# A change to a kernel

A Trainium2 kernel in raw Bass. Each change is traced through the code before it is run; then its result is given, and at the end why.

## The inputs

From the reference program:

~~~python
kernel_name = 'mk_flamingo_gated_d1_seqx_r8_9b323c'
~~~

The reference program's inputs, by name, type and shape:

~~~text
x: float32 [32, 64, 128]
ctx_1024: float32 [32, 64, 128]
mask_BxS2_bk0: bool [32, 64]
g_xattn: float32 [1]
g_ffn: float32 [1]
L0_xattn_g1: float32 [128]
L0_xattn_b1: float32 [128]
L0_xattn_g2: float32 [128]
L0_xattn_b2: float32 [128]
L0_xattn_Wq: float32 [128, 1024]
L0_xattn_Wkv: float32 [128, 2048]
L0_xattn_Wout: float32 [1024, 128]
L0_ffn_gate_w: float32 [8, 128]
L0_ffn_wi_gate: float32 [8, 512, 128]
L0_ffn_wi_up: float32 [8, 512, 128]
L0_ffn_wo: float32 [8, 128, 512]
~~~

## The kernel

This version passes the check below. Parts that the changes do not touch are left out, as marked.

~~~python
from contextlib import ExitStack
import concourse.bass as bass
from concourse import mybir
F32 = mybir.dt.float32
F32R = mybir.dt.float32r
BF16 = mybir.dt.bfloat16
U32 = mybir.dt.uint32
I32 = mybir.dt.int32
U8 = mybir.dt.uint8
ALU = mybir.AluOpType
ACT = mybir.ActivationFunctionType
AX_X = mybir.AxisListType.X
P = 128
B, S, D = 32, 64, 128
HEADS, DH = 16, 64
EPS = 1e-5
E, F = 8, 512
TOP_K = 2
N = B * S
CAP = max(int(N / E * 1.25), 1)
ROWS = TOP_K * CAP
SLOTS = E * ROWS
SCALE = 1.0 / float(DH) ** 0.5
MASKED = 1e30
GB = 4
NG = B // GB
HALVES = 2 * GB
PAIRS = 4
GT = GB * S
# ... lines 30 to 32 left out
FC = F // P
SC = ROWS // P
NT = N // P
HEADS_OF_SLOT = {2: (0, 3), 3: (3, 6), 4: (6, 9), 5: (9, 12), 6: (12, 14), 7: (14, 16)}
assert ROWS % P == 0 and CAP <= 512 and NG % 2 == 0
def flamingo_block(nc, x, ctx_in, mask, g_xattn, g_ffn, g1, b1, g2, b2, Wq, Wkv, Wout,
                   gate_w, wi_gate, wi_up, wo, out):
    with ExitStack() as ctx:
        def sb(name, shape, dt=F32, scope=ctx):
            return scope.enter_context(nc.sbuf_tensor(name, shape, dt))
        def bank(name):
            return ctx.enter_context(nc.psum_tensor(name, [P, 512], F32))
        def sem(name):
            return ctx.enter_context(nc.semaphore(name))
# ... lines 47 to 49 left out
        y_tokens = nc.dram_tensor("y_tokens", (TOP_K * N, D), F32).ap()
        x1_tokens = nc.dram_tensor("x1_tokens", (N, D), F32).ap()
        ident = sb("ident", [P, P])
        before = sb("before", [P, P], BF16)
# ... lines 54 to 67 left out
        A = sb("A", [P, 2, HEADS, D], F32R)
        Bw = sb("Bw", [P, 2, HEADS, D], F32R)
        tok = sb("tok", [P, 2, GB, D])
        X = sb("X", [P, 2, 2, GB, D], F32R)
        XT = sb("XT", [P, 2, 2, GB, P], F32R)
# ... lines 73 to 76 left out
        mask_u8 = sb("mask_u8", [1, 2, GT], U8)
        mask_g = sb("mask_g", [1, 2, GB, S], BF16)
# ... lines 79 to 109 left out
        wts_all = sb("wts_all", [P, NT, TOP_K])
        row_i = sb("row_i", [P, 2, SC], U32)
        with ExitStack() as first:
            wq_sb = sb("wq_sb", [P, HEADS * DH], F32, first)
            wkv_sb = sb("wkv_sb", [P, 2 * HEADS * DH], F32, first)
            wout_sb = sb("wout_sb", [P, HEADS // 2, D], F32, first)
            gate_sb = sb("gate_sb", [E, D], F32, first)
            w_t = sb("w_t", [P, 3 * HEADS // 2, P], F32, first)
            empty = sb("empty", [P, SC, ROW], F32, first)
        with ExitStack() as second:
# ... lines 120 to 133 stand in the diff
            part = sb("part", [P, NT, D], F32, fourth)
            final = sb("final", [P, NT, D], F32, fourth)
        sc_bank = [bank("sc0"), bank("sc1")]
        tr_bank = bank("tr")
        px_bank = bank("pxb")
        q_bank = [bank("q0"), bank("q1")]
        y_bank = bank("yb")
        r_bank = bank("rb")
        setup_banks = [sc_bank[0], sc_bank[1], tr_bank, px_bank, q_bank[0], q_bank[1]]
        in_qkv, in_wout, in_affine, in_small = sem("in_qkv"), sem("in_wout"), sem("in_affine"), sem("in_small")
        in_tok = [sem("in_tok0"), sem("in_tok1")]
        in_resid = [sem("in_resid0"), sem("in_resid1")]
        empty_ready, slots_empty = sem("empty_ready"), sem("slots_empty")
        const_step, consts = sem("const_step"), sem("consts")
        gate_copied, tanh_done = sem("gate_copied"), sem("tanh_done")
        wt_done, wt_copied = sem("wt_done"), sem("wt_copied")
        ab_done, ab_hi, ab_lo = sem("ab_done"), sem("ab_hi"), sem("ab_lo")
        gate_done = sem("gate_done")
        stats_step, rstd_step = sem("stats_step"), sem("rstd_step")
        normed_done, scaled_done, tok_done = sem("normed_done"), sem("scaled_done"), sem("tok_done")
        X_hi, X_lo = sem("X_hi"), sem("X_lo")
        xt_done, xt_hi, xt_lo = sem("xt_done"), sem("xt_hi"), sem("xt_lo")
        q_done, q_hi, q_lo = sem("q_done"), sem("q_hi"), sem("q_lo")
        mask_ready = sem("mask_ready")
        s_done, max_done, exp_done = sem("s_done"), sem("max_done"), sem("exp_done")
        recip_done, norm_done = sem("recip_done"), sem("norm_done")
        tr_done, tr_hi, tr_lo = sem("tr_done"), sem("tr_hi"), sem("tr_lo")
        px_done, px_hi, px_lo = sem("px_done"), sem("px_hi"), sem("px_lo")
        y_done, y_copied, yt_done = sem("y_done"), sem("y_copied"), sem("yt_done")
        x1_done, t_stats_step, t_rstd_step = sem("x1_done"), sem("t_stats_step"), sem("t_rstd_step")
        xn_done, xnt_done, xnt_copied = sem("xn_done"), sem("xnt_done"), sem("xnt_copied")
        logits_done, route_step, place_step = sem("logits_done"), sem("route_step"), sem("place_step")
        gap_done, ratio_done, wts_done = sem("gap_done"), sem("ratio_done"), sem("wts_done")
        onehot_done, pos_done, counts_step = sem("onehot_done"), sem("pos_done"), sem("counts_step")
        slot_done = sem("slot_done")
        x1_stored, in_x1, wts_kept = [sem("x1_stored0"), sem("x1_stored1")], sem("in_x1"), sem("wts_kept")
# ... lines 170 to 180 stand in the diff
        def apart(eng):
            eng.sem_inc(waits_met, 1)
        def schedule(eng, body):
            body(0, 0, False, False, True, True)
            body(1, 1, True, False, True, True)
            with eng.Fori(1, NG // 2 - 1) as it:
                body(it * 2, 0, True, True, True, True)
                body(it * 2 + 1, 1, True, True, True, True)
# ... lines 189 to 202 stand in the diff
        def _(sp):
            def load_tok(n, p):
                sp.dma_start(tok[0:S, p], ctx_in[n * GB:(n + 1) * GB].rearrange("b s d -> s b d")).then_inc(in_tok[p], 16)
                sp.dma_start(tok[S:P, p], x[n * GB:(n + 1) * GB].rearrange("b s d -> s b d")).then_inc(in_tok[p], 16)
                sp.dma_start(mask_u8[:, p], mask[n * GB:(n + 1) * GB].rearrange("b s -> (b s)").unsqueeze(0)
                             ).then_inc(in_tok[p], 16)
            def load_resid(n, p):
                sp.dma_start(x1[:, p], x_flat[n * GT:(n + 1) * GT, :].rearrange("(c p) d -> p c d", p=P)
                             ).then_inc(in_resid[p], 16)
            sp.dma_start(wq_sb[:], Wq).then_inc(in_qkv, 16)
            load_tok(0, 0)
            sp.dma_start(wkv_sb[:], Wkv).then_inc(in_qkv, 16)
            sp.dma_start(wout_sb[:], Wout.rearrange("(c p) e -> p c e", p=P)).then_inc(in_wout, 16)
# ... lines 216 to 218 left out
            sp.wait_ge(empty_ready, 2)
            for e in range(E):
                sp.dma_start(x_slots[e * ROWS:(e + 1) * ROWS, :].rearrange("(c p) d -> p c d", p=P),
                             empty[:]).then_inc(slots_empty, 16)
            for c in range(TOP_K * NT // 4):
                sp.dma_start(y_tokens[c * 512:(c + 1) * 512, :].rearrange("(c p) d -> p c d", p=P),
                             empty[:, 0:4, 0:D]).then_inc(slots_empty, 16)
# ... lines 226 to 231 stand in the diff
                sp.dma_start(x1_tokens[n * GT:(n + 1) * GT, :].rearrange("(c p) d -> p c d", p=P), x1[:, p]
                             ).then_inc(x1_stored[p], 16)
            for n in range(2, NG):
                p = n % 2
                store_x1(n - 2, p)
# ... lines 237 to 242 stand in the diff
                load_resid(n, p)
                sp.wait_ge(scattered[p], n // 2 * 16 * TC * TOP_K)
                sp.sem_inc(xn_free, 1)
            def load_expert(e, p):
                for j, w in enumerate((wi_gate, wi_up)):
                    sp.dma_start(ew[:, p, j], w[bass.ds(e, 1)].rearrange("o (c p) d -> p (o c) d", p=P)
                                 ).then_inc(in_ew[p], 16)
                sp.dma_start(ew[:, p, 2], wo[bass.ds(e, 1)].rearrange("o d (c f) -> d (o c) f", c=FC)
                             ).then_inc(in_ew[p], 16)
            def load_inputs(e, p):
                sp.dma_start(xe[:, p], x_slots[bass.ds(e * ROWS, ROWS), :].rearrange("(c p) d -> p c d", p=P)
                             ).then_inc(in_xe[p], 16)
            sp.wait_ge(s_done, LAST)
# ... lines 256 to 259 left out
            for p in range(2):
                sp.wait_ge(scattered[p], 16 * TOP_K * NT // 2)
            load_inputs(0, 0)
            load_inputs(1, 1)
            for p in range(2):
# ... lines 265 to 274 stand in the diff
                next_expert(it * 2 + 1, 1)
            sp.wait_ge(y_sent, 16 * SC * E)
            for r in range(4):
                for k in range(TOP_K):
                    row = k * N + r * 512
                    sp.dma_start(y_pick[:, k, 4 * r:4 * r + 4], y_tokens[row:row + 512, :].rearrange(
                        "(c p) d -> p c d", p=P)).then_inc(picked[r], 16)
            for r in range(4):
                sp.wait_ge(final_done, 4 * r + 4)
                sp.dma_start(out_flat[r * 512:(r + 1) * 512, :].rearrange("(c p) d -> p c d", p=P),
                             final[:, 4 * r:4 * r + 4]).then_inc(stored, 16)
            sp.wait_ge(stored, 64)
        @block.gpsimd
        def _(pool):
# ... lines 289 to 292 left out
            for s in (wts_kept, counts_step, y_copied):
                pool.sem_inc(s, 1)
            pool.sem_inc(xn_free, 2)
# ... lines 296 to 320 left out
            const(pool.affine_select(out=row_offset[:], in_=row_offset[:], compare_op=ALU.is_gt, fill=float(N),
                                     base=CAP, pattern=[[-P, SC]], channel_multiplier=-1))
# ... lines 323 to 326 left out
            pool.sem_inc(consts, 1)
            def ln_rstd(n):
                pool.wait_ge(stats_step, n * 2 * GB + 2 * GB)
                apart(pool)
                pool.tensor_scalar(var_adj[:], moments[:, :, 1], var_scale[:, 0:1], var_eps[:, 0:1],
# ... lines 332 to 362 stand in the diff
            def normalise(u, i):
                pool.wait_ge(recip_done, u + 1)
                pool.tensor_tensor(probs[:, i % 2], probs[:, i % 2],
                                   rsums[:, i % 2].unsqueeze(2).broadcast_to((P, PAIRS, P)), ALU.mult
                                   ).then_inc(norm_done, 1)
            def token_rstd(n):
                pool.wait_ge(t_stats_step, n * 2 * TC + 2 * TC)
                apart(pool)
# ... lines 371 to 373 left out
            def number_tokens(n, p):
                pool.wait_ge(xn_free, n + 1)
                apart(pool)
                pool.tensor_copy(xn[:, p, :, D], token_f[:, bass.ds(n * TC, TC)]).then_inc(xn_done, 1)
            def count_tokens(n):
# ... lines 379 to 385 left out
                pool.tensor_copy(wts_all[:, bass.ds(n * TC, TC), :], wts_g[:]).then_inc(wts_kept, 1)
            def scatter(n, p, k):
# ... lines 388 to 390 left out
                for c in range(TC):
                    i = TOP_K * c + k
                    pool.indirect_dma_start(x_slots, bass.IndirectOffsetOnAxis(slot[:, p, i:i + 1], 0),
                                            xn[:, p, c], None, bounds_check=SLOTS - 1, oob_is_err=False
                                            ).then_inc(scattered[p], 16)
            pool.wait_ge(slots_empty, 16 * (E + TOP_K * NT // 4))
            def group(g, p, y, tail, ln, more):
                for i in range(HALVES):
                    normalise(g * HALVES + i, i)
                    if tail and i == 0:
                        token_rstd(g - 2)
                        number_tokens(g - 2, p)
# ... lines 403 to 412 stand in the diff
                        scatter(g - 2, p, 0)
                    if tail and i == 7:
                        scatter(g - 2, p, 1)
            schedule(pool, group)
            for n in (NG - 2, NG - 1):
                token_rstd(n)
                number_tokens(n, n % 2)
# ... lines 420 to 441 stand in the diff
            act.dma_start(gains[:, 1:2], g_ffn.partition_broadcast(P)).then_inc(in_small, 16)
            act.dma_start(gate_sb[:], gate_w).then_inc(in_small, 16)
            act.wait_ge(in_small, 48)
            act.activation(tanhs[:], gains[:], ACT.Tanh).then_inc(tanh_done, 1)
            for k in range(6):
                act.wait_ge(wt_done, k + 1)
                act.copy(flat(w_t[:, 4 * k:4 * k + 4]), setup_banks[k][:]).then_inc(wt_copied, 1)
# ... lines 449 to 454 stand in the diff
                h0 = 8 * (k % 4 // 2) + k % 2
                dst = (A if k < 4 else Bw)[:, 0, h0:h0 + 7:2]
                act.activation(dst, setup_banks[k % 6][:].rearrange("p (h d) -> p h d", h=4), ACT.Copy,
                               scale=SCALE if k < 4 else 1.0).then_inc(ab_hi, 1)
            for k in range(8):
                ab_round(k)
            xt_round(1, 1, y_bank)
            def q_round(n, p, k):
                act.wait_ge(q_done, n * 8 + k + 1)
                act.copy(q[:, p, 0, :, 2 * k:2 * k + 2, :].rearrange("p b h s -> p h b s"),
                         q_bank[k % 2][:].rearrange("p (h b s) -> p h b s", h=2, b=GB)).then_inc(q_hi, 1)
# ... lines 466 to 476 left out
            def probs_round(v, i, early):
                act.wait_ge(tr_done, v + 1)
                if not early:
                    act.wait_ge(px_done, v - 1)
                act.copy(probs_t[:, i % 2, 0], tr_bank[:]).then_inc(tr_hi, 1)
            def px_round(v, p, i):
                b, hf = divmod(i, 2)
                act.wait_ge(px_done, v + 1)
                act.copy(flat(px[:, p, 0, b, 8 * hf:8 * hf + 8]), px_bank[:]).then_inc(px_hi, 1)
            def copy_y(n):
                act.wait_ge(y_done, n + 1)
                act.copy(flat(yt[:]), y_bank[:, 0:GT]).then_inc(y_copied, 1)
            def copy_xnt(n):
                act.wait_ge(xnt_done, n + 1)
                act.copy(flat(xn_t[:]), r_bank[:, 0:GT]).then_inc(xnt_copied, 1)
# ... lines 492 to 494 left out
            act.wait_ge(slots_empty, 16 * (E + TOP_K * NT // 4))
            def group(g, p, y, tail, ln, more):
                start = isinstance(g, int) and g == 0
                for i in range(HALVES):
                    u = g * HALVES + i
# ... lines 500 to 505 stand in the diff
                        probs_round(u - 1, (i - 1) % 2, start and i < 3)
                    if tail and i == 2:
                        copy_xnt(g - 2)
                    if tail and i == 4:
                        gate_ratio(g - 2)
                    if y and i == 7:
                        copy_y(g - 1)
                    if ln and i == 7:
                        xt_round(g + 2, p, r_bank)
            schedule(act, group)
# ... lines 516 to 552 stand in the diff
                for t, (a, b) in enumerate(((0, 0), (0, 1), (1, 0))):
                    mm = pe.matmul(o, w(a), v(b), start=start and t == 0, stop=stop and t == 2, **kw)
                return mm
            pe.wait_ge(consts, 1)
            pe.wait_ge(in_qkv, 32)
            for k in range(6):
                for j in range(4):
                    c = 4 * k + j
                    src = wq_sb[:, c * P:(c + 1) * P] if c < 8 else wkv_sb[:, (c - 8) * P:(c - 7) * P]
                    mm = pe.transpose(setup_banks[k][:, j * P:(j + 1) * P], src, ident[:])
                mm.then_inc(wt_done, 1)
            def transpose_tok(n, p, dst):
                pe.wait_ge(tok_done, n + 1)
                for b in range(GB):
                    mm = pe.transpose(dst[:, b * P:(b + 1) * P], tok[:, p, b], ident[:])
                mm.then_inc(xt_done, 1)
            transpose_tok(0, 0, r_bank)
            pe.wait_ge(in_small, 48)
            pe.transpose(y_bank[:, 0:E], gate_sb[:], ident[0:E, 0:E]).then_inc(gate_done, 1)
            pe.wait_ge(in_wout, 16)
            pe.wait_ge(wt_copied, 6)
            for k in range(8):
                if k >= 6:
                    pe.wait_ge(ab_lo, k - 5)
                for j in range(4):
# ... lines 578 to 583 left out
                    mm = pe.matmul(setup_banks[k % 6][:, j * P:(j + 1) * P], lhs, rhs, start=True, stop=True)
                mm.then_inc(ab_done, 1)
            def project(n, p, k, fresh=False):
                if not fresh:
                    pe.wait_ge(q_lo, n * 8 + k - 1)
                for h in (2 * k, 2 * k + 1):
                    mm = product(q_bank[k % 2][:, (h % 2) * GT:(h % 2 + 1) * GT], lambda a: A[:, a, h],
                                 lambda b: XT[:, p, b, :, S:P], GT)
                mm.then_inc(q_done, 1)
# ... lines 593 to 598 left out
            def scores(g, p, u, i, early):
                b, hf = divmod(i, 2)
                if i == 0:
                    pe.wait_ge(q_lo, g * 8 + 8)
                    pe.wait_ge(mask_ready, g + 1)
# ... lines 604 to 608 left out
                for j in range(PAIRS):
                    h = 2 * (PAIRS * hf + j)
                    mm = product(s[:, j], lambda a: flat(q[:, p, a, b, h:h + 2]), lambda c: XT[:, p, c, b], P,
                                 start=False, stop=j == PAIRS - 1, skip_group_check=True)
                mm.then_inc(s_done, 1)
            def transpose_probs(v, i, early):
                pe.wait_ge(norm_done, v + 1)
                if not early:
                    pe.wait_ge(tr_lo, v)
                for j in range(PAIRS):
                    mm = pe.transpose(tr_bank[:, j * P:(j + 1) * P], probs[:, i % 2, j], ident[:])
                mm.then_inc(tr_done, 1)
            def mix(v, p, i, early):
                pe.wait_ge(tr_lo, v + 1)
# ... lines 623 to 626 left out
                product(px_bank[:], lambda a: X[:, p, a, i // 2], lambda b: probs_t[:, i % 2, b], 512
                        ).then_inc(px_done, 1)
            mix_group = [0]
            def out_heads(n, p, h0, h1):
                if h0 == 0:
                    pe.wait_ge(px_lo, n * HALVES + HALVES)
                    pe.wait_ge(y_copied, n + 1)
                for h in range(h0, h1):
                    mm = product(y_bank[:, 0:GT], lambda a: Bw[:, a, h], lambda b: px[:, p, b, :, h], GT,
                                 start=h == 0, stop=h == HEADS - 1)
                if h1 == HEADS:
                    mm.then_inc(y_done, 1)
            def transpose_y(n):
                pe.wait_ge(y_copied, n + 2)
                for c in range(TC):
                    mm = pe.transpose(r_bank[:, c * P:(c + 1) * P], yt[:, c], ident[:])
                mm.then_inc(yt_done, 1)
            def transpose_xn(n, p):
                pe.wait_ge(xn_done, n * (TC + 1) + TC + 1)
                for c in range(TC):
                    mm = pe.transpose(r_bank[:, c * P:(c + 1) * P], xn[:, p, c, 0:D], ident[:])
                mm.then_inc(xnt_done, 1)
            def route_logits(n):
                pe.wait_ge(xnt_copied, n + 1)
                for c in range(TC):
                    mm = pe.matmul(r_bank[:, c * E:(c + 1) * E], xn_t[:, c], gate_t[:], start=True, stop=True)
                mm.then_inc(logits_done, 1)
            def positions(n):
                pe.wait_ge(onehot_done, n + 1)
                pe.wait_ge(counts_step, n * TC + 1)
                for c in range(TC):
# ... lines 658 to 662 left out
                    mm = pe.matmul(o, ones[:], counts[:], start=False, stop=True)
                mm.then_inc(pos_done, 1)
            def group(g, p, y, tail, ln, more):
                start = isinstance(g, int) and g == 0
                for i in range(HALVES):
# ... lines 668 to 690 left out
                    if not (start and i < 2):
                        mix(u - 2, p if i >= 2 else 1 - p, (i - 2) % HALVES, start and i == 2)
# ... lines 693 to 696 left out
            mix(LAST - 2, 1, HALVES - 2, False)
            transpose_probs(LAST - 1, 1, False)
            transpose_xn(NG - 2, 0)
            mix(LAST - 1, 1, HALVES - 1, False)
# ... lines 701 to 773 stand in the diff
                dve.wait_ge(in_tok[p], loads * 48)
                for b in range(GB):
                    dve.bn_stats(stats[:, b], tok[:, p, b]).then_inc(stats_step, 1)
                dve.wait_ge(stats_step, n * 2 * GB + GB)
                if not isinstance(n, int):
                    apart(dve)
                for b in range(GB):
                    dve.bn_aggr(moments[:, b], stats[:, b]).then_inc(stats_step, 1)
            def ln_normalise(n, p):
                dve.wait_ge(rstd_step, n * 2 + 2)
                for b in range(GB):
                    ins = dve.tensor_scalar(tok[:, p, b], tok[:, p, b], moments[:, b, 0:1], rstd[:, b:b + 1],
                                            ALU.subtract, ALU.mult)
                ins.then_inc(normed_done, 1)
            def rest(out_lo, full, hi, wait_for, value, done, scale=None):
                dve.wait_ge(wait_for, value)
                if scale is None:
                    dve.tensor_tensor(out_lo, full, hi.bitcast(F32), ALU.subtract).then_inc(done, 1)
                else:
                    dve.scalar_tensor_tensor(out_lo, full, scale, hi.bitcast(F32), ALU.mult, ALU.subtract
# ... lines 794 to 801 stand in the diff
            dve.tensor_copy(gate_t[:], y_bank[:, 0:E]).then_inc(gate_copied, 1)
            xt_rest(0, 0, r_bank)
            for k in range(8):
                dst = A if k < 4 else Bw
                h0 = 8 * (k % 4 // 2) + k % 2
                rest(dst[:, 1, h0:h0 + 7:2], setup_banks[k % 6][:].rearrange("p (h d) -> p h d", h=4),
                     dst[:, 0, h0:h0 + 7:2], ab_hi, k + 1, ab_lo, SCALE if k < 4 else None)
            xt_rest(1, 1, y_bank)
# ... lines 810 to 834 left out
            def residual(n, p, nh):
                dve.wait_ge(yt_done, n + 1)
                dve.wait_ge(in_resid[p], nh * 16 + 16)
                dve.scalar_tensor_tensor(flat(x1[:, p]), r_bank[:, 0:GT], tanhs[:, 0:1], flat(x1[:, p]),
                                         ALU.mult, ALU.add).then_inc(x1_done, 1)
# ... lines 840 to 846 left out
            def token_norm(n, p):
                dve.wait_ge(t_rstd_step, n * 2 + 2)
                dve.wait_ge(xn_free, n + 1)
                for c in range(TC):
                    dve.tensor_scalar(xn[:, p, c, 0:D], x1[:, p, c], t_moments[:, c, 0:1], t_rstd[:, c:c + 1],
                                      ALU.subtract, ALU.mult).then_inc(xn_done, 1)
            ROUTE = 6
            def route(n):
# ... lines 855 to 864 left out
                dve.tensor_tensor(gap[:], top[:, :, 1], top[:, :, 0], ALU.subtract).then_inc(gap_done, 1)
# ... lines 866 to 873 left out
            def place(n, p):
# ... lines 875 to 893 left out
                dve.tensor_scalar(wts_g[:], wts[:], tanhs[:, 1:2], None, ALU.mult).then_inc(wts_done, 1)
# ... lines 895 to 898 left out
            def group(g, p, y, tail, ln, more):
                start = isinstance(g, int) and g == 0
                gh = g // 2 if isinstance(g, int) else half[0]
                for i in range(HALVES):
# ... lines 903 to 906 left out
                    if not (start and i < 2):
                        px_rest(u - 2, p if i >= 2 else 1 - p, (i - 2) % HALVES)
                    if not (not more and i == 7):
                        row_max(u + 1, i + 1, start and i < 1)
                    if not (start and i < 1):
                        probs_rest(u - 1, i - 1)
                    if tail and i == 0:
                        residual(g - 2, p, gh - 1)
                    if tail and i == 1:
# ... lines 916 to 921 stand in the diff
                        ln_normalise(g + 2, p)
                    if tail and i == 6:
                        place(g - 2, p)
                    if ln and i == 7:
                        xt_rest(g + 2, p, r_bank)
# ... lines 927 to 929 left out
            with dve.Fori(1, NG // 2 - 1) as it:
                half[0] = it
                group(it * 2, 0, True, True, True, True)
                group(it * 2 + 1, 1, True, True, True, True)
            group(NG - 2, 0, True, True, False, True)
            group(NG - 1, 1, True, True, False, False)
            residual(NG - 2, 0, NG // 2 - 1)
            px_rest(LAST - 2, 1, HALVES - 2)
            probs_rest(LAST - 1, 1)
            token_norm(NG - 2, 0)
# ... lines 940 to 979 stand in the diff
                dve.wait_ge(picked[r], 16 * TOP_K)
                for c in range(4 * r, 4 * r + 4):
                    dve.scalar_tensor_tensor(part[:, c], y_pick[:, 0, c], wts_all[:, c, 0:1], x1_all[:, c],
                                             ALU.mult, ALU.add).then_inc(part_done, 1)
                dve.wait_ge(part_done, 4 * r + 4)
                for c in range(4 * r, 4 * r + 4):
                    dve.scalar_tensor_tensor(final[:, c], y_pick[:, 1, c], wts_all[:, c, 1:2], part[:, c],
                                             ALU.mult, ALU.add).then_inc(final_done, 1)
# ... lines 988 to 1006 left out
~~~

## The check

Each version is built for the chip and then run in the instruction-level simulator with its race detector on. The run must end, and the outputs must be finite and agree with the reference within bounds. A version can fail by a data race, a semaphore race, a deadlock, NaN or inf, wrong values, a read of memory that it has not written, or a refusal by the build. The simulator fills memory that was never written with NaN and refuses most reads of bytes that still belong to an earlier tile. The race detector takes semaphore waits and drains, with what follows from them, as order. Queue order serves between TensorE's matmuls and transposes, except in the row-tile case below; on another engine it does not order a compute instruction's write after an earlier compute instruction's read, whatever the distance. It also counts as data races, when nothing orders them, two engines on one PSUM bank and 32-partition quadrant, reads included; two matmuls from different row tiles of one tiling mode into one bank and quadrant; and two Pool instructions in which different Q7 cores both read or both write the same 16 partitions, the cores being counted from each operand's start partition. A wait on an engine's compute instruction covers its earlier compute instructions. Most reads of SBUF or PSUM bytes last written under another tensor's name are refused, padding included.

## Change 1, to the kernel above

~~~diff
--- before.py
+++ after.py
@@ -120,14 +120,15 @@
             px = sb("px", [P, 2, 2, GB, HEADS, S], F32R, second)
             q = sb("q", [P, 2, 2, GB, HEADS, S], F32R, second)
         with ExitStack() as third:
-            hid = sb("hid", [P, 2, 2, FC, ROWS], F32R, third)
-            hid_full = sb("hid_full", [P, 2, ROWS], F32, third)
+            hid = sb("hid", [P, TOP_K, 2, FC, CAP], F32R, third)
+            hid_full = sb("hid_full", [P, 4, CAP], F32, third)
+            yet = sb("yet", [P, ROWS], F32, third)
             ye = sb("ye", [P, 2, SC, D], F32, third)
             silu = sb("silu", [P, 2, CAP], F32, third)
             xe_t = sb("xe_t", [P, 2, 2, SC * P], F32R, third)
             xe = sb("xe", [P, 2, SC, ROW], F32, third)
+            ewt = sb("ewt", [P, 2, 3, 2, FC, P], F32R, third)
             ew = sb("ew", [P, 2, 3, FC, P], F32, third)
-            ewt = sb("ewt", [P, 2, 3, 2, FC, P], F32R, third)
             x1_all = sb("x1_all", [P, NT, D], F32, third)
         with ExitStack() as fourth:
             y_pick = sb("y_pick", [P, TOP_K, NT, D], F32, fourth)
@@ -170,11 +171,10 @@
         scattered, xn_free = [sem("scattered0"), sem("scattered1")], sem("xn_free")
         in_ew = [sem("in_ew0"), sem("in_ew1")]
         in_xe = [sem("in_xe0"), sem("in_xe1")]
-        ewt_done, ewt_hi, ewt_lo = sem("ewt_done"), sem("ewt_hi"), sem("ewt_lo")
-        xet_done, xet_hi, xet_lo, rows_done = sem("xet_done"), sem("xet_hi"), sem("xet_lo"), sem("rows_done")
+        turned, turned_hi, turned_lo, rows_done = sem("turned"), sem("turned_hi"), sem("turned_lo"), sem("rows_done")
         gu_done, silu_done, hid_done = sem("gu_done"), sem("silu_done"), sem("hid_done")
         hid_hi, hid_lo = sem("hid_hi"), sem("hid_lo")
-        ye_done, ye_copied, ye_free, y_sent = sem("ye_done"), sem("ye_copied"), sem("ye_free"), sem("y_sent")
+        yet_done, yet_copied, ye_done, ye_copied, ye_free, y_sent = sem("yet_done"), sem("yet_copied"), sem("ye_done"), sem("ye_copied"), sem("ye_free"), sem("y_sent")
         waits_met = sem("waits_met")
         picked = [sem(f"picked{r}") for r in range(4)]
         part_done, final_done, stored = sem("part_done"), sem("final_done"), sem("stored")
@@ -189,14 +189,27 @@
             body(NG - 2, 0, True, True, False, True)
             body(NG - 1, 1, True, True, False, False)
         def experts(eng, body):
-            body(0, 0, True, True)
-            with eng.Fori(0, E // 2 - 1) as it:
-                body(it * 2 + 1, 1, False, True)
-                body(it * 2 + 2, 0, False, True)
-            body(E - 1, 1, False, False)
+            body(0, 0, 1)
+            body(1, 1, 2)
+            with eng.Fori(1, E // 2 - 1) as it:
+                body(it * 2, 0, it + 1)
+                body(it * 2 + 1, 1, it + 2)
+            body(E - 2, 0, E // 2)
+            body(E - 1, 1, None)
+        TURNS = 5
+        TURN_AFTER = {1: 0, 3: 1, 4: 2, 5: 3, 6: 4}
+        UNITS = TOP_K * FC
         def flat(ap):
             names = "abcdef"[:ap.ndim - 1]
             return ap.rearrange(f"p {' '.join(names)} -> p ({' '.join(names)})")
+        def turned_into(part, p, j):
+            if j < 3:
+                return flat(ewt[:, p, j, part])
+            return xe_t[:, p, part, 0:512] if j == 3 else xe_t[:, p, part, 512:ROWS]
+        def turn_bank(e, j):
+            if isinstance(e, int) and e == 0:
+                return (sc_bank[0], sc_bank[1], q_bank[0], r_bank, tr_bank)[j]
+            return r_bank if j % 2 else tr_bank
         LAST = NG * HALVES
         block = ctx.enter_context(nc.Block())
         @block.sync
@@ -226,6 +239,7 @@
             for n in range(2, 5):
                 sp.wait_ge(xt_done, n - 1)
                 sp.wait_ge(X_lo, n - 1)
+                sp.wait_ge(mask_ready, n - 1)
                 load_tok(n, n % 2)
             def store_x1(n, p):
                 sp.wait_ge(x1_done, n + 1)
@@ -237,6 +251,7 @@
                 if n + 3 < NG:
                     sp.wait_ge(xt_done, n + 2)
                     sp.wait_ge(X_lo, n + 2)
+                    sp.wait_ge(mask_ready, n + 2)
                     load_tok(n + 3, 1 - p)
                 sp.wait_ge(x1_stored[p], n // 2 * 16)
                 sp.wait_ge(xn_done, (n - 1) * (TC + 1))
@@ -265,10 +280,9 @@
                 sp.wait_ge(x1_stored[p], NG // 2 * 16)
             sp.dma_start(x1_all[:], x1_tokens.rearrange("(c p) d -> p c d", p=P)).then_inc(in_x1, 16)
             def next_expert(e, p):
-                sp.wait_ge(ewt_done, e * 3 + 3)
+                sp.wait_ge(turned, e * TURNS + TURNS)
                 load_expert(e + 2, p)
                 sp.wait_ge(rows_done, e + 1)
-                sp.wait_ge(xet_done, e * 2 + 2)
                 load_inputs(e + 2, p)
             with sp.Fori(0, E // 2 - 1) as it:
                 next_expert(it * 2, 0)
@@ -332,31 +346,25 @@
                                    ALU.mult, ALU.add).then_inc(rstd_step, 1)
                 pool.wait_ge(rstd_step, n * 2 + 1)
                 pool.tensor_tensor(rstd[:], var_adj[:], minus_half[:], ALU.pow).then_inc(rstd_step, 1)
-            def ln_affine(n, p):
+            def ln_gain(n, p):
                 pool.wait_ge(normed_done, n + 1)
                 pool.tensor_tensor(tok[:, p], tok[:, p], affine[:, 0:1, :].broadcast_to((P, GB, D)),
                                    ALU.mult).then_inc(scaled_done, 1)
+            def ln_shift(n, p):
                 pool.wait_ge(scaled_done, n + 1)
                 pool.tensor_tensor(tok[:, p], tok[:, p], affine[:, 1:2, :].broadcast_to((P, GB, D)),
                                    ALU.add).then_inc(tok_done, 1)
-            def split_tok(n, p, fresh=False):
-                if not fresh:
-                    pool.wait_ge(px_done, (n - 1) * HALVES)
-                pool.wait_ge(tok_done, n + 1)
-                apart(pool)
-                pool.tensor_copy(X[:, p, 0], tok[:, p]).then_inc(X_hi, 1)
+            def split_tok(n, p):
                 pool.wait_ge(X_hi, n + 1)
                 pool.tensor_tensor(X[:, p, 1], tok[:, p], X[:, p, 0].bitcast(F32), ALU.subtract).then_inc(X_lo, 1)
-            def group_mask(n, p):
-                pool.tensor_scalar(mask_g[:, p].rearrange("a b s -> a (b s)"), mask_u8[:, p], MASKED, MASKED,
-                                   ALU.mult, ALU.subtract).then_inc(mask_ready, 1)
             ln_rstd(0)
             pool.wait_ge(in_affine, 4 * 16)
-            ln_affine(0, 0)
+            ln_gain(0, 0)
+            ln_shift(0, 0)
             ln_rstd(1)
-            ln_affine(1, 1)
-            group_mask(0, 0)
-            split_tok(0, 0, fresh=True)
+            ln_gain(1, 1)
+            ln_shift(1, 1)
+            split_tok(0, 0)
             pool.memset(empty[:], 0.0).then_inc(empty_ready, 1)
             pool.wait_ge(empty_ready, 1)
             pool.memset(empty[:, :, D:ROW], EMPTY).then_inc(empty_ready, 1)
@@ -403,10 +411,11 @@
                     if ln and i == 2:
                         ln_rstd(g + 2)
                     if more and i == 3:
-                        group_mask(g + 1, 1 - p)
-                        split_tok(g + 1, 1 - p, fresh=isinstance(g, int) and g == 0)
+                        split_tok(g + 1, 1 - p)
                     if ln and i == 4:
-                        ln_affine(g + 2, p)
+                        ln_gain(g + 2, p)
+                    if ln and i == 5:
+                        ln_shift(g + 2, p)
                     if tail and i == 5:
                         count_tokens(g - 2)
                     if tail and i == 6:
@@ -420,22 +429,36 @@
                 count_tokens(n)
                 scatter(n, n % 2, 0)
                 scatter(n, n % 2, 1)
-            def expert(e, p, first, more):
-                for f in range(FC):
-                    pool.wait_ge(hid_hi, e * FC + f + 1)
-                    pool.tensor_tensor(hid[:, p, 1, f], hid_full[:, f % 2], hid[:, p, 0, f].bitcast(F32),
-                                       ALU.subtract).then_inc(hid_lo, 1)
-                if not first:
-                    pool.wait_ge(y_sent, e * 16 * SC)
-                pool.sem_inc(ye_free, 1)
+            def hidden_rest(e, u):
+                k, f = divmod(u, FC)
+                pool.wait_ge(hid_hi, e * UNITS + u + 1)
+                pool.tensor_tensor(hid[:, k, 1, f], hid_full[:, u % 4], hid[:, k, 0, f].bitcast(F32),
+                                   ALU.subtract).then_inc(hid_lo, 1)
+            def send_rows(e, p, c):
+                pool.indirect_dma_start(y_tokens, bass.IndirectOffsetOnAxis(row_i[:, p, c:c + 1], 0),
+                                        ye[:, p, c], None, bounds_check=TOP_K * N - 1, oob_is_err=False
+                                        ).then_inc(y_sent, 16)
+            def rows_copied(e):
                 pool.wait_ge(rows_done, e + 1)
                 pool.wait_ge(ye_copied, e * 2 + 2)
                 apart(pool)
-                for c in range(SC):
-                    pool.indirect_dma_start(y_tokens, bass.IndirectOffsetOnAxis(row_i[:, p, c:c + 1], 0),
-                                            ye[:, p, c], None, bounds_check=TOP_K * N - 1, oob_is_err=False
-                                            ).then_inc(y_sent, 16)
+            def expert(e, p, number):
+                first = isinstance(e, int) and e == 0
+                if not first:
+                    if not (isinstance(e, int) and e == 1):
+                        pool.wait_ge(y_sent, (e - 1) * 16 * SC)
+                    pool.sem_inc(ye_free, 1)
+                for u in range(UNITS):
+                    hidden_rest(e, u)
+                    if not first and u == FC - 1:
+                        rows_copied(e - 1)
+                    if not first and u >= FC - 1:
+                        send_rows(e - 1, 1 - p, u - FC + 1)
             experts(pool, expert)
+            pool.wait_ge(y_sent, (E - 1) * 16 * SC)
+            rows_copied(E - 1)
+            for c in range(SC):
+                send_rows(E - 1, 1, c)
         @block.scalar
         def _(act):
             act.dma_start(gains[:, 0:1], g_xattn.partition_broadcast(P)).then_inc(in_small, 16)
@@ -449,6 +472,12 @@
             def xt_round(n, p, src):
                 act.wait_ge(xt_done, n + 1)
                 act.copy(flat(XT[:, p, 0]), src[:]).then_inc(xt_hi, 1)
+            def X_round(n, p):
+                if not (isinstance(n, int) and n < 2):
+                    act.wait_ge(px_done, (n - 1) * HALVES)
+                act.wait_ge(tok_done, n + 1)
+                act.copy(X[:, p, 0], tok[:, p]).then_inc(X_hi, 1)
+            X_round(0, 0)
             xt_round(0, 0, r_bank)
             def ab_round(k):
                 act.wait_ge(ab_done, k + 1)
@@ -500,6 +529,8 @@
                     softmax(u, i, start and i < 2)
                     if more:
                         q_round(g + 1, 1 - p, i)
+                    if more and i == 3:
+                        X_round(g + 1, 1 - p)
                     if not (start and i < 2):
                         px_round(u - 2, p if i >= 2 else 1 - p, (i - 2) % HALVES)
                     if not (start and i < 1):
@@ -516,37 +547,45 @@
             px_round(LAST - 2, 1, HALVES - 2)
             probs_round(LAST - 1, 1, False)
             px_round(LAST - 1, 1, HALVES - 1)
-            def weights_round(e, p, j):
-                act.wait_ge(ewt_done, e * 3 + j + 1)
-                act.copy(flat(ewt[:, p, j, 0]), tr_bank[:]).then_inc(ewt_hi, 1)
+            def turn_round(e, p, j):
+                act.wait_ge(turned, e * TURNS + j + 1)
+                dst = turned_into(0, p, j)
+                act.copy(dst, turn_bank(e, j)[:, 0:dst.shape[1]]).then_inc(turned_hi, 1)
             copy_xnt(NG - 2)
             gate_ratio(NG - 2)
             copy_y(NG - 1)
             for j in range(3):
-                weights_round(0, 0, j)
+                turn_round(0, 0, j)
             copy_xnt(NG - 1)
             gate_ratio(NG - 1)
-            def inputs_round(e, p):
-                act.wait_ge(xet_done, e * 2 + 1)
-                act.copy(xe_t[:, p, 0, 0:512], r_bank[:]).then_inc(xet_hi, 1)
-                act.wait_ge(xet_done, e * 2 + 2)
-                act.copy(xe_t[:, p, 0, 512:ROWS], tr_bank[:, 0:ROWS - 512]).then_inc(xet_hi, 1)
-            def hid_round(e, p, f):
-                act.wait_ge(hid_done, e * 2 * FC + 2 * f + 2)
-                act.copy(hid[:, p, 0, f], hid_full[:, f % 2]).then_inc(hid_hi, 1)
-            inputs_round(0, 0)
-            def expert(e, p, first, more):
-                for i in range(2 * FC):
-                    act.wait_ge(gu_done, e * 2 * FC + i + 1)
-                    act.activation(silu[:, i % 2], sc_bank[i % 2][:, 0:CAP], ACT.Silu).then_inc(silu_done, 1)
-                    if i in (2, 4, 6):
-                        hid_round(e, p, i // 2 - 1)
-                        if more:
-                            weights_round(e + 1, 1 - p, i // 2 - 1)
-                hid_round(e, p, FC - 1)
-                if more:
-                    inputs_round(e + 1, 1 - p)
+            turn_round(0, 0, 3)
+            turn_round(0, 0, 4)
+            def hid_round(e, u):
+                k, f = divmod(u, FC)
+                act.wait_ge(hid_done, e * UNITS + u + 1)
+                act.copy(hid[:, k, 0, f], hid_full[:, u % 4]).then_inc(hid_hi, 1)
+            def copy_yet(e, k):
+                act.wait_ge(yet_done, e * TOP_K + k + 1)
+                act.copy(yet[:, k * CAP:(k + 1) * CAP], px_bank[:, 0:CAP]).then_inc(yet_copied, 1)
+            def expert(e, p, number):
+                first = isinstance(e, int) and e == 0
+                for u in range(UNITS):
+                    act.wait_ge(gu_done, e * UNITS + u + 1)
+                    act.activation(silu[:, u % 2], sc_bank[u % 2][:, 0:CAP], ACT.Silu).then_inc(silu_done, 1)
+                    if not (first and u == 0):
+                        if u == 0:
+                            hid_round(e - 1, UNITS - 1)
+                        else:
+                            hid_round(e, u - 1)
+                    if u == 3 and not first:
+                        copy_yet(e - 1, 1)
+                    if u == 6:
+                        copy_yet(e, 0)
+                    if number is not None and u in TURN_AFTER:
+                        turn_round(e + 1, 1 - p, TURN_AFTER[u])
             experts(act, expert)
+            hid_round(E - 1, UNITS - 1)
+            copy_yet(E - 1, 1)
         @block.tensor
         def _(pe):
             def product(o, w, v, n, start=True, stop=True, **kw):
@@ -701,73 +740,72 @@
             route_logits(NG - 2)
             out_heads(NG - 1, 1, 0, HEADS)
             positions(NG - 2)
-            def transpose_weights(e, p, j, loaded):
+            def turn(e, p, j, number):
+                if not (isinstance(e, int) and e == 0):
+                    pe.wait_ge(turned_lo, e * TURNS + j - 1)
                 if j == 0:
-                    pe.wait_ge(in_ew[p], loaded)
-                pe.wait_ge(ewt_lo, e * 3 + j) if not (isinstance(e, int) and e * 3 + j == 0) else pe.wait_ge(tr_lo, LAST)
-                for c in range(FC):
-                    mm = pe.transpose(tr_bank[:, c * P:(c + 1) * P], ew[:, p, j, c], ident[:])
-                mm.then_inc(ewt_done, 1)
-            def transpose_inputs(e, p, loaded):
-                pe.wait_ge(in_xe[p], loaded)
-                pe.wait_ge(ewt_lo, e * 3 + 3)
-                for c in range(SC):
-                    b, o = (r_bank, c) if c < 4 else (tr_bank, 0)
-                    mm = pe.transpose(b[:, o * P:(o + 1) * P], xe[:, p, c, 0:D], ident[:])
-                    if c == 3:
-                        mm.then_inc(xet_done, 1)
-                mm.then_inc(xet_done, 1)
-            transpose_weights(0, 0, 0, 48)
+                    pe.wait_ge(in_ew[p], number * 48)
+                if j == 3:
+                    pe.wait_ge(in_xe[p], number * 16)
+                chunks = (ew[:, p, j, c] for c in range(FC)) if j < 3 else (
+                    xe[:, p, c, 0:D] for c in range((j - 3) * 4, min(SC, (j - 2) * 4)))
+                for c, chunk in enumerate(chunks):
+                    mm = pe.transpose(turn_bank(e, j)[:, c * P:(c + 1) * P], chunk, ident[:])
+                mm.then_inc(turned, 1)
+            turn(0, 0, 0, 1)
             pe.wait_ge(slot_done, NG - 1)
             transpose_y(NG - 1)
-            transpose_weights(0, 0, 1, 48)
+            turn(0, 0, 1, 1)
             transpose_xn(NG - 1, 1)
-            transpose_weights(0, 0, 2, 48)
+            turn(0, 0, 2, 1)
             route_logits(NG - 1)
             positions(NG - 1)
             pe.wait_ge(slot_done, NG)
-            transpose_inputs(0, 0, 16)
-            def expert(e, p, first, more):
-                eh = e // 2 if isinstance(e, int) else expert_half[0]
-                pe.wait_ge(xet_lo, e * 2 + 2)
-                for i in range(2 * FC):
-                    f, k = divmod(i, 2)
-                    if not (first and i < 2):
-                        pe.wait_ge(hid_done, e * 2 * FC + i - 1)
-                    for j, b in enumerate((sc_bank[i % 2], q_bank[i % 2])):
-                        mm = product(b[:, 0:CAP], lambda a: ewt[:, p, j, a, f],
-                                     lambda c: xe_t[:, p, c, k * CAP:(k + 1) * CAP], CAP)
-                    mm.then_inc(gu_done, 1)
-                    if more and i in (1, 3, 5):
-                        transpose_weights(e + 1, 1 - p, i // 2, eh * 48 + 48)
-                if more:
-                    transpose_inputs(e + 1, 1 - p, eh * 16 + 16)
-                pe.wait_ge(hid_lo, (e + 1) * FC)
-                if not first:
+            turn(0, 0, 3, 1)
+            turn(0, 0, 4, 1)
+            def gate_up(e, p, u):
+                k, f = divmod(u, FC)
+                if not (isinstance(e, int) and e == 0 and u < 2):
+                    pe.wait_ge(hid_done, e * UNITS + u - 1)
+                for j, b in enumerate((sc_bank[u % 2], q_bank[u % 2])):
+                    mm = product(b[:, 0:CAP], lambda a: ewt[:, p, j, a, f],
+                                 lambda c: xe_t[:, p, c, k * CAP:(k + 1) * CAP], CAP)
+                mm.then_inc(gu_done, 1)
+            def down(e, p, k):
+                pe.wait_ge(hid_lo, e * UNITS + (k + 1) * FC)
+                if not (isinstance(e, int) and e == 0 and k == 0):
+                    pe.wait_ge(yet_copied, e * TOP_K + k)
+                for f in range(FC):
+                    mm = product(px_bank[:, 0:CAP], lambda a: ewt[:, p, 2, a, f], lambda b: hid[:, k, b, f], CAP,
+                                 start=f == 0, stop=f == FC - 1)
+                mm.then_inc(yet_done, 1)
+            def turn_back(e):
+                pe.wait_ge(yet_copied, e * TOP_K + 2)
+                if not (isinstance(e, int) and e == 0):
                     pe.wait_ge(ye_copied, e * 2)
                 for c in range(SC):
-                    b, o = (y_bank, c) if c < 4 else (px_bank, 0)
-                    for f in range(FC):
-                        mm = product(b[:, o * P:(o + 1) * P], lambda a: hid[:, p, a, f, c * P:(c + 1) * P],
-                                     lambda w: ewt[:, p, 2, w, f], P, start=f == 0, stop=f == FC - 1)
+                    b, o = (y_bank, c) if c < 4 else (px_bank, 3)
+                    mm = pe.transpose(b[:, o * P:(o + 1) * P], yet[:, c * P:(c + 1) * P], ident[:])
                     if c == 3:
                         mm.then_inc(ye_done, 1)
                 mm.then_inc(ye_done, 1)
-            expert_half = [0]
-            def with_half(e, p, first, more):
-                expert_half[0] = half_of(e, p)
-                expert(e, p, first, more)
-            loop = [None]
-            def half_of(e, p):
-                if isinstance(e, int):
-                    return (e + 1) // 2
-                return loop[0] + 1
-            with_half(0, 0, True, True)
-            with pe.Fori(0, E // 2 - 1) as it:
-                loop[0] = it
-                with_half(it * 2 + 1, 1, False, True)
-                with_half(it * 2 + 2, 0, False, True)
-            with_half(E - 1, 1, False, False)
+            def expert(e, p, number):
+                first = isinstance(e, int) and e == 0
+                for u in range(UNITS):
+                    if u == 0:
+                        pe.wait_ge(turned_lo, e * TURNS + TURNS)
+                    gate_up(e, p, u)
+                    if u == 1 and not first:
+                        down(e - 1, 1 - p, 1)
+                    if u == 3 and not first:
+                        turn_back(e - 1)
+                    if u == 5:
+                        down(e, p, 0)
+                    if number is not None and u in TURN_AFTER:
+                        turn(e + 1, 1 - p, TURN_AFTER[u], number)
+            experts(pe, expert)
+            down(E - 1, 1, 1)
+            turn_back(E - 1)
         @block.vector
         def _(dve):
             def ln_stats(n, p, loads):
@@ -794,8 +832,12 @@
                                              ).then_inc(done, 1)
             def xt_rest(n, p, src):
                 rest(flat(XT[:, p, 1]), src[:], flat(XT[:, p, 0]), xt_hi, n + 1, xt_lo)
+            def group_mask(n, p):
+                dve.tensor_scalar(mask_g[:, p].rearrange("a b s -> a (b s)"), mask_u8[:, p], MASKED, MASKED,
+                                  ALU.mult, ALU.subtract).then_inc(mask_ready, 1)
             ln_stats(0, 0, 1)
             ln_normalise(0, 0)
+            group_mask(0, 0)
             ln_stats(1, 1, 1)
             ln_normalise(1, 1)
             dve.wait_ge(gate_done, 1)
@@ -916,6 +958,8 @@
                         token_norm(g - 2, p)
                     if ln and i == 2:
                         ln_stats(g + 2, p, gh + 2)
+                    if more and i == 3:
+                        group_mask(g + 1, 1 - p)
                     if tail and i == 3:
                         route(g - 2)
                     if ln and i == 4:
@@ -940,40 +984,43 @@
             px_rest(LAST - 1, 1, HALVES - 1)
             route(NG - 2)
             place(NG - 2, 0)
-            def weights_rest(e, p, j):
-                rest(flat(ewt[:, p, j, 1]), tr_bank[:], flat(ewt[:, p, j, 0]), ewt_hi, e * 3 + j + 1, ewt_lo)
-            weights_rest(0, 0, 0)
+            def turn_rest(e, p, j):
+                dst, hi = turned_into(1, p, j), turned_into(0, p, j)
+                rest(dst, turn_bank(e, j)[:, 0:dst.shape[1]], hi, turned_hi, e * TURNS + j + 1, turned_lo)
+            turn_rest(0, 0, 0)
             residual(NG - 1, 1, NG // 2 - 1)
-            weights_rest(0, 0, 1)
+            turn_rest(0, 0, 1)
             token_norm(NG - 1, 1)
-            weights_rest(0, 0, 2)
+            turn_rest(0, 0, 2)
             route(NG - 1)
             place(NG - 1, 1)
-            def inputs_rest(e, p):
-                rest(xe_t[:, p, 1, 0:512], r_bank[:], xe_t[:, p, 0, 0:512], xet_hi, e * 2 + 1, xet_lo)
-                rest(xe_t[:, p, 1, 512:ROWS], tr_bank[:, 0:ROWS - 512], xe_t[:, p, 0, 512:ROWS],
-                     xet_hi, e * 2 + 2, xet_lo)
-            inputs_rest(0, 0)
-            def expert(e, p, first, more):
-                for i in range(2 * FC):
-                    f, k = divmod(i, 2)
-                    dve.wait_ge(silu_done, e * 2 * FC + i + 1)
-                    if k == 0 and not (first and f < 2):
-                        dve.wait_ge(hid_lo, e * FC + f - 1)
-                    dve.tensor_tensor(hid_full[:, f % 2, k * CAP:(k + 1) * CAP], silu[:, i % 2],
-                                      q_bank[i % 2][:, 0:CAP], ALU.mult).then_inc(hid_done, 1)
-                    if more and i in (2, 4, 6):
-                        weights_rest(e + 1, 1 - p, i // 2 - 1)
-                if more:
-                    inputs_rest(e + 1, 1 - p)
+            turn_rest(0, 0, 3)
+            turn_rest(0, 0, 4)
+            def copy_rows(e, p):
+                dve.wait_ge(ye_done, e * 2 + 1)
+                dve.tensor_copy(flat(ye[:, p, 0:4]), y_bank[:]).then_inc(ye_copied, 1)
+                dve.wait_ge(ye_done, e * 2 + 2)
+                dve.tensor_copy(ye[:, p, 4], px_bank[:, 3 * P:4 * P]).then_inc(ye_copied, 1)
+            def expert(e, p, number):
+                first = isinstance(e, int) and e == 0
+                for u in range(UNITS):
+                    dve.wait_ge(silu_done, e * UNITS + u + 1)
+                    if not (first and u < 4):
+                        dve.wait_ge(hid_lo, e * UNITS + u - 3)
+                    dve.tensor_tensor(hid_full[:, u % 4], silu[:, u % 2], q_bank[u % 2][:, 0:CAP], ALU.mult
+                                      ).then_inc(hid_done, 1)
+                    if u == 4 and not first:
+                        if not (isinstance(e, int) and e == 1):
+                            dve.wait_ge(ye_free, e - 1)
+                        copy_rows(e - 1, 1 - p)
+                    if number is not None and u in TURN_AFTER:
+                        turn_rest(e + 1, 1 - p, TURN_AFTER[u])
                 if not first:
                     dve.wait_ge(ye_free, e)
                 dve.tensor_tensor(row_i[:, p], xe[:, p, :, D], row_offset[:], ALU.add).then_inc(rows_done, 1)
-                dve.wait_ge(ye_done, e * 2 + 1)
-                dve.tensor_copy(flat(ye[:, p, 0:4]), y_bank[:]).then_inc(ye_copied, 1)
-                dve.wait_ge(ye_done, e * 2 + 2)
-                dve.tensor_copy(ye[:, p, 4], px_bank[:, 0:D]).then_inc(ye_copied, 1)
             experts(dve, expert)
+            dve.wait_ge(ye_free, E - 1)
+            copy_rows(E - 1, 1)
             dve.wait_ge(in_x1, 16)
             dve.wait_ge(wts_kept, NG + 1)
             for r in range(4):
~~~

### Trace

1. Hunks in order.
- Third scope: `hid` becomes [P,2,2,4,320], `hid_full` four slots, new `yet`; `ewt` moves before `ew`.
- Semaphores: `turned*`, `yet_done`, `yet_copied` replace `ewt_*`, `xet_*`.
- `experts` peels experts 0, 1, 6, 7 and passes `number`; `turn_bank` picks banks, with `sc_bank[0]`, `sc_bank[1]`, `q_bank[0]`, `r_bank`, `tr_bank` for expert 0.
- SP: `mask_ready` waits before `load_tok`; `next_expert` waits `turned`.
- Pool: `ln_affine` split; `X` hi copy and `group_mask` leave; scatter of `ye` delayed one expert.
- ACT: `X_round`, `turn_round`, `hid_round`, `copy_yet` from `px_bank`.
- PE: `turn`, `gate_up`, `down` into `px_bank[:, 0:CAP]`, `turn_back` into `y_bank` and `px_bank` columns 384:512.
- DVE: `group_mask`, `turn_rest`, `copy_rows`.
Constants: CAP=320, ROWS=640, SC=5, FC=4, UNITS=8, NG=8, TURNS=5.

2. `group_mask` on DVE. Is `mask_u8[:, p]` loaded? `group_mask(0, 0)` follows `ln_stats(0, 0, 1)`, which waits `in_tok[0] >= 48`. `group_mask(g + 1, 1 - p)` at i=3 follows `ln_stats(g+1)` of group g-1. The reload `load_tok(n)` waits `mask_ready >= n-1`, which is mask n-2 done: same slot, covered. For `load_tok(n + 3)` the wait n+2 is mask n+1, again the same parity. The reader of `mask_g` in `scores` is left out; DVE has waited in `row_max` on later scores, and those lines are left out too.

3. `X_round` on ACT. It waits `px_done >= (n-1)*8`, so mixes of group n-2 (v up to (n-1)*8-1) have read the slot; for n=2 that is 8. It waits `tok_done >= n+1`. In group g at i=3 this needs mix v=8g-1, issued on PE at i=1, and `ln_shift(g+1)`, done in group g-1. No cycle. Pool's `split_tok` write of `X[:, p, 1]` inherits the `px_done` order through `X_hi`. SP reloads `tok` after `X_lo`, which follows `X_hi`.

4. Turns of expert 0, which skip `turned_lo`. `turn(0,0,0)` writes `sc_bank[0]`: PE has passed `norm_done >= LAST` in `transpose_probs(LAST - 1)`, downstream of the softmax readers. `q_bank[0]` is covered by `q_lo >= 64` in `scores` at g=7. `r_bank` at j=3 follows `pe.wait_ge(slot_done, NG)`. `tr_bank` at j=4 follows `mix` waiting `tr_lo >= LAST`. `gate_up(0,0,0)` rewrites `sc_bank[0]` and `q_bank[0]` after `turned_lo >= 5`.

5. Turns for e≥1. `turned_lo >= 5e+j-1` means turn index 5e+j-2 is evacuated. Banks run tr, r, tr, r, tr, then tr again at the next j=0. Is index 5e-1 (tr) covered at j=0? The wait gives only 5e-1 increments, that is index 5e-2. But `turn(e+1, ..., 0)` comes after `turned_lo >= 5e+5` at u=0 of expert e, which covers all of e's turns. Closed by that line. `number`: expert 1 gets 48, expert 2 gets 96, it=1 gives expert 3 96 and expert 4 144, expert 7 gets 192; each equals (e//2+1)*48.

6. `ewt` slot reuse. `turn_round(e+1, 1-p, 2)` at u=4 overwrites `ewt[:, 1-p, 2]`, last read by `down(e-1, 1-p, 1)` at u=1. ACT waits `turned` from a later PE instruction, so it is covered, and DVE follows via `turned_hi`. `down` uses `ewt[:, p, 2]` transposed, with hidden on partitions, as lhsT; the output is [d, rows], which `turn_back` transposes.

7. `hid` and `hid_full`. `hid_round(e, 0)` writes `hid[:, 0]` after `gu_done` of u=1; `down(e-1, 0)` was earlier on PE. `hid_round(e, 4)` runs after `gu_done` of u=5, later than `down(e-1, 1)`. DVE's `hid_lo >= 8e+u-3` frees slot u%4 of unit u-4. `silu[:, u%2]` is freed through `gu_done`, whose matmul waited `hid_done >= 8e+u-1`.

8. `px_bank` now has three users: PE writes, ACT `copy_yet` reads 0:320, DVE `copy_rows` reads 384:512. All span 128 partitions. The Trainium skill, page "PSUM — Partial Sum Buffer", states that two engines on one bank and quadrant collide even at disjoint columns, so each pair needs a wait. Sequence on PE in expert e=1:
- u=1 `down(0,1)` waits `yet_copied >= 1`; writes `px_bank`; `yet_done`=2.
- ACT u=3 `copy_yet(0,1)`; `yet_copied`=2.
- u=3 `turn_back(0)` waits `yet_copied >= 2`; writes columns 384:512; `ye_done`=2.
- DVE at u=4, after `hid_done` reaches 8+4+1=13, runs `copy_rows(0)` and reads `px_bank[:, 3*P:4*P]`, incrementing `ye_copied` to 2.
- PE u=5: `gate_up(1,1,5)` waits `hid_done >= 8+5-1 = 12`, the DVE multiply of u=3. Then `down(1,1,0)`.

9. Is `down(1, 1, 0)` ordered after DVE's read? Its waits are `hid_lo >= 8+4 = 12` and `yet_copied >= 2`. `hid_lo`=12 is Pool's `hidden_rest(1, 3)`, after `hid_hi >= 12`, which is `hid_round(1, 3)` after `hid_done >= 12`: DVE's u=3 multiply, issued before `copy_rows`. Pool's `rows_copied(0)`, with `ye_copied >= 2`, comes after `hidden_rest(1, 3)` in the loop body, so it does not feed `hid_lo`=12. `yet_copied`=2 comes from ACT. `turn(2, 0, 2)` at u=4 waits `turned_lo >= 10+2-1 = 11`, which is `turn_rest(2,0,0)` at DVE u=1. ACT's waits up to `hid_round(1,3)` are `gu_done`, `yet_done` and `turned`, all from PE. `pe.wait_ge(ye_copied, e * 2)` stands only in `turn_back`, and is skipped for e=0. The latest DVE point known to PE is therefore u=3. The matmul writes into `px_bank[:, 0:320]` are unordered against the DVE read of the same bank: a bank conflict, present for every e from 1 to 7. `turn(2,0,3)` waits `turned_lo >= 12`, DVE u=3, and comes after `down` anyway.

10. `ye` and `row_i`. Pool raises `ye_free` to e after `y_sent >= (e-1)*80`, expert e-2 sent. DVE writes `row_i[:, p]` after `ye_free >= e`: covered. `copy_rows(e-1)` waits `ye_free >= e-1`, expert e-3 sent, same slot. Each `y_sent` wait equals all scatters issued so far. `send_rows` runs c=0..4 for u=3..7.

11. Deadlock at u=3: Pool's `rows_copied(0)` needs DVE u=4, which needs `hid_lo >= 9` and `ye_done`; `turn_back(0)` needs ACT u=3 only. DVE u=7 needs `hid_lo >= 8e+4`, issued before Pool blocks. No cycle.

12. Space: `hid` halves from 40960 to 20480 bytes per partition, `yet` adds 2560, so the scope shrinks. The reordering shifts which second-scope bytes `ew` and `ewt` alias; the waits before the first `load_expert` are partly left out.

13. Weighing. No build refusal or deadlock is found in the printed lines. The earliest fault shown is that of step 9: PE's `down(e, p, 0)` and DVE's `copy_rows(e - 1, 1 - p)` share `px_bank` with no semaphore chain between them, first at expert 1. The missing order is structural, not dependent on schedule, so the race detector is expected to report it. The forecast is a data race.

Verdict before the run: it fails with a data race (chance of passing: 6 in 100).

### Result

The version failed with a data race.

~~~text
PsumBankConflict: PSUM bank conflict (core 0): PE WRITE(pxb) and the earlier DVE READ(pxb) both use PSUM bank 3, partitions 0-31, and nothing orders them: the earlier instruction is DVE instruction #741 and engine PE is only synchronized with DVE instructions through #737.
Prior Instruction I-6480 : DVE TensorCopy wait:S[ye_done]>=2 out=[dt.float32@ye_set+512:[[1280, 128], [1, 128]]] in=[dt.float32@pxb_set+384:[[512, 128], [1, 128]]]  update:S[ye_copied]++1
Current Instruction I-4578 :  PE Matmult wait:S[yet_copied]>=2 out=[dt.float32@pxb_set:[[512, 128], [1, 320]]] in=[dt.float32r@hid_set:[[5120, 128], [1, 320]], dt.float32r@ewt_set+5120:[[6144, 128], [1, 128]]] start_tensor_calc=True stop_tensor_calc=False tile_size=(128, 128) tile_position=(0, 0) 
~~~

## Trying a fix

Step 9 names this fault. DVE #741, waiting `ye_done` >= 2, is `copy_rows(0, 0)` reading `pxb`; the PE Matmult, waiting `yet_copied` >= 2, starts `down(1, 1, 0)`, while PE knows DVE only through #737. The first half must await `ye_copied` >= 2e; the second half follows it.

~~~diff
--- before.py
+++ after.py
@@ -776,4 +776,6 @@
                 if not (isinstance(e, int) and e == 0 and k == 0):
                     pe.wait_ge(yet_copied, e * TOP_K + k)
+                if k == 0 and not (isinstance(e, int) and e == 0):
+                    pe.wait_ge(ye_copied, e * 2)
                 for f in range(FC):
                     mm = product(px_bank[:, 0:CAP], lambda a: ewt[:, p, 2, a, f], lambda b: hid[:, k, b, f], CAP,
~~~

`ye_copied` >= 2e covers both copies of `copy_rows(e - 1, 1 - p)`, so the matmuls at u=5 follow DVE's bank read. DVE reaches those copies at u=4, needing only `turn_back` from u=3, earlier units and `ye_free`, which Pool raises before its units, so no cycle appears. The remaining risk is a fault that this one hid, such as an alias of `final` or of the moved `xe` or `ewt`; the printed chains seem to order those. Chance of passing: 87 in 100.

The patched version passed the check.

The run confirms that the added wait orders PE's matmul after DVE's read and causes no deadlock; the patched version was not run on a chip. It cures the fault and gives up the overlap of `down(e, p, 0)` with `copy_rows`. The forecast's "needing only `turn_back` from u=3, earlier units and `ye_free`" is too narrow: DVE also passes `silu_done` of u=4 first. Its "the printed chains seem to order those" says too much for the tiles that alias the second scope: some of the waits before the first `load_expert` are left out, and for them only the simulator's pass speaks.

## Why change 1 failed

The deciding rule stands in the check's description and in the Trainium skill, page "PSUM — Partial Sum Buffer": two engines on one bank and quadrant collide even at disjoint columns. Before the change, `pe.wait_ge(ye_copied, e * 2)` preceded the expert's matmuls into `px_bank`; the change kept it only in `turn_back`, one expert later. By that page an overlap on a chip raises `PSUM_COLLISION` and mostly gives the reader wrong data.

The trace in hindsight. Step 9 decided it, on the PSUM rule and sequence of step 8, which hold. One sentence of step 9 is false: ACT's waits up to `hid_round(1, 3)` are not all from PE, since each `hid_round` also waits on `hid_done`, which DVE raises. They reach no further than DVE's u=3 multiply, so the conclusion of step 9 stands. Steps 2, 4 and 12 rested on left-out lines: the reader of `mask_g`, the softmax and routing code behind `norm_done` and `slot_done`, and the waits before the first `load_expert`. The patched version keeps those lines unchanged and passed, which settles them for the simulator alone. The trace named no second fault, and the run showed none.

To carry over. When a change packs a second result into spare columns of a PSUM bank or delays its evacuation by a stage, list every engine that touches the bank in the same quadrants and find, for each matmul into it, the wait or chain of waits that puts it after the last access by each other engine; disjoint columns do not separate them.
